# A change to a kernel

A Trainium2 kernel in raw Bass. Each change is traced through the code before it is run; then its result is given, and at the end why.

## The inputs

From the reference program:

~~~python
kernel_name = 'mk_adaln_attn_ffn_d1_seqx_r8_38d985'
~~~

The reference program's inputs, by name, type and shape:

~~~text
x: float32 [128, 32, 512]
itok_B_0_15: int32 [128]
itok_B_3_7: int32 [128]
L0_cond_weights: float32 [16, 32, 32]
L0_attn_w_qkv: float32 [1536, 512]
L0_attn_q_ln_w: float32 [512]
L0_attn_q_ln_b: float32 [512]
L0_attn_k_ln_w: float32 [512]
L0_attn_k_ln_b: float32 [512]
L0_attn_w_out: float32 [512, 512]
L0_cond2_weight: float32 [8, 512, 512]
L0_ffn_gate_w: float32 [512, 8]
L0_ffn_up_w: float32 [512, 1024]
L0_ffn_down_w: float32 [1024, 512]
L0_ffn_fc1_w: float32 [512, 256]
L0_ffn_fc2_w: float32 [256, 512]
L0_ffn_expert_w: float32 [256, 256]
L0_ffn_ln_gamma: float32 [512]
L0_ffn_ln_beta: float32 [512]
~~~

## The kernel

This version passes the check below. Parts that the changes do not touch are left out, as marked.

~~~python
from contextlib import ExitStack
import numpy as np
import concourse.bass as bass
from concourse import mybir
F32 = mybir.dt.float32
F32R = mybir.dt.float32r
BF16 = mybir.dt.bfloat16
I32 = mybir.dt.int32
U16 = mybir.dt.uint16
ALU = mybir.AluOpType
ACT = mybir.ActivationFunctionType
AX = mybir.AxisListType
P = 128
BATCHES, SEQ, DM = 128, 32, 512
TOKENS = BATCHES * SEQ
BPT = P // SEQ
TILES = TOKENS // P
KC = DM // P
HEADS, HD = 32, 16
HPC = P // HD
HG = HEADS // BPT
# ... lines 22 to 24 left out
VD = HD + 1
VW = BPT * VD
# ... lines 27 to 29 left out
INNER = 1024
FC = INNER // P
# ... lines 32 to 34 left out
GROUP = 4
GROUPS = TILES // GROUP
UP_CHUNKS = KC * INNER // DM
ROUTE_CHUNKS = KC
CHUNKS = UP_CHUNKS + ROUTE_CHUNKS + FC
# ... lines 40 to 46 left out
C_IDENT = C_BIAS + HEADS * SEQ
# ... lines 48 to 55 left out
def head_order():
    n = np.arange(HEADS).reshape(KC, ROWS, HPR)
# ... lines 58 to 61 left out
def constants():
# ... lines 63 to 65 left out
    m = np.arange(1, HEADS + 1, dtype=np.float32) * np.float32(8 / HEADS)
# ... lines 67 to 80 left out
def program(nc, x, style_ids, adapter_ids, style_w, wqkv, wo, qk_ln, w2, w_up, w_down, fc1t, expert,
# ... lines 82 to 87 left out
    ffn_parts = [nc.dram_tensor(f"ffn_{n}", [CHUNKS, P, DM], F32, kind="Internal").ap() for n in ("high", "low")]
# ... lines 89 to 94 left out
    def overlaid(name, shape, dt=F32):
        with ExitStack() as stack:
            return tiles_in(stack)(name, shape, dt)
    def psum(name, shape, dt=F32):
        return top.enter_context(nc.psum_tensor(name, shape, dt))
    def sem(name):
        return top.enter_context(nc.semaphore(name))
    cst = sb("cst", [P, C_SIZE])
    ident = cst[:, C_IDENT:C_WMASK]
    bias = cst[:, C_BIAS:C_IDENT].rearrange("p (h k) -> p h k", h=HEADS)
# ... lines 105 to 129 left out
    early_route = overlaid("early_route", [P, 2, DM])
# ... lines 131 to 133 left out
    asb = tiles_in(att)
    wqkv_hi = asb("wqkv_hi", [P, 3, KC, DM], F32R)
    wqkv_lo = asb("wqkv_lo", [P, 3, KC, DM], F32R)
    h_hi = [asb(f"h_hi{i}", [P, KC, P], F32R) for i in range(2)]
    h_lo = [asb(f"h_lo{i}", [P, KC, P], F32R) for i in range(2)]
    xt = [asb(f"xt{i}", [P, DM]) for i in range(4)]
    qn = [asb(f"qn{i}", [P, DM]) for i in range(2)]
    kn = [asb(f"kn{i}", [P, DM]) for i in range(2)]
    style_rows = [asb(f"style_rows{i}", [P, SEQ]) for i in range(XR)]
    style_bd = [asb(f"style_bd{i}", [P, BPT, SEQ]) for i in range(2)]
    vf = [asb(f"vf{i}", [P, DM]) for i in range(2)]
    q_hi = asb("q_hi", [P, KC, P], BF16)
    q_lo = asb("q_lo", [P, KC, P], BF16)
    wo_hi = asb("wo_hi", [P, BPT, DM], F32R)
    wo_lo = asb("wo_lo", [P, BPT, DM], F32R)
    v_hl = [asb(f"v_hl{i}", [P, 2, HEADS, VD], BF16) for i in range(VR)]
# ... lines 150 to 153 left out
    ids_col = psb("ids_col", [P, 1], I32)
    style_col = psb("style_col", [P, 1], I32)
    idr = psb("idr", [P, BATCHES])
    idc = psb("idc", [P, 1])
    stylec = psb("stylec", [P, 1])
    keyr = psb("keyr", [P, BATCHES])
    keyc = psb("keyc", [P, 1])
    before = psb("before", [P, BATCHES])
    after = psb("after", [P, BATCHES])
# ... lines 163 to 165 left out
    at_rank = psb("at_rank", [P, BATCHES])
    style_of = psb("style_of", [P, SEQ])
    row_of = psb("row_of", [P, SEQ])
    within = psb("within", [P, 1])
    within_i = psb("within_i", [P, 1], I32)
    place_i = psb("place_i", [P, 1], I32)
    place = psb("place", [P, 1])
    first = psb("first", [P, 1])
    earlier = psb("earlier", [P, 1])
    slot_no = psb("slot_no", [P, 1])
    column = psb("column", [P, 1])
    onehot = psb("onehot", [P, SLOTS * BPT])
    scaled = psb("scaled", [P, TILES])
    table_f = [psb(f"table_f{i}", [P, SLOTS]) for i in range(4)]
    prep.close()
    k_hl = asb("k_hl", [P, 2, KC * P], BF16)
    probsT = asb("probsT", [P, HEADS * SEQ])
# ... lines 183 to 188 stand in the diff
    xt.append(asb("xt6", [P, DM]))
    stats = [asb(f"stats{i}", [P, 2, 6]) for i in range(2)]
    mean_var = [asb(f"mean_var{i}", [P, 2, 2]) for i in range(2)]
    var_eps = [asb(f"var_eps{i}", [P, 2]) for i in range(2)]
    neg_mean = [asb(f"neg_mean{i}", [P, 2]) for i in range(2)]
    rstd = [asb(f"rstd{i}", [P, 2]) for i in range(2)]
    shift = [asb(f"shift{i}", [P, 2]) for i in range(2)]
    row_max = asb("row_max", [P, HEADS])
    recip = asb("recip", [P, 2, 4, BPT])
    on = asb("on", [P, BPT, HG, HD])
    o_hi = asb("o_hi", [P, BPT, P], F32R)
    o_lo = asb("o_lo", [P, BPT, P], F32R)
    xt.append(asb("xt7", [P, DM]))
    x1t = [asb(f"x1t{i}", [P, DM]) for i in range(2)]
    att.close()
    TOK = GROUP * P
    u_hi, u_lo = [None] * FC, [None] * FC
    def u_tiles(chunks, parts=("u_hi", "u_lo")):
# ... lines 207 to 209 left out
    up_hi = sb("up_hi", [P, UP_CHUNKS, DM], F32R)
    u_tiles(range(4), ("u_hi",))
    up_lo = sb("up_lo", [P, UP_CHUNKS, DM], F32R)
# ... lines 213 to 215 left out
    y_words = [overlaid("y_words0", [P, KC, TOK])]
# ... lines 217 to 220 left out
    y_words.append(overlaid("y_words1", [P, KC, TOK]))
    yT_lo.append(sb("yT_lo1", [P, KC, TOK], F32R))
    route_hi = sb("route_hi", [P, ROUTE_CHUNKS, DM], F32R)
    route_lo = sb("route_lo", [P, ROUTE_CHUNKS, DM], F32R)
    sb("pad", [P, 160])
    down_hi = sb("down_hi", [P, FC, DM], F32R)
    down_lo = sb("down_lo", [P, FC, DM], F32R)
    u_tiles(range(5, FC))
# ... lines 229 to 238 left out
    fsb = tiles_in(first_y)
    planes = fsb("planes", [P, 2, TOK], U16)
    y_word = fsb("y_word", [P, TOK])
    y_high = fsb("y_high", [P, TOK], F32R)
    y_low = fsb("y_low", [P, TOK], F32R)
    first_y.close()
    total = [sb(f"total{i}", [P, DM]) for i in range(2)]
    ot = [sb(f"ot{i}", [P, DM]) for i in range(2)]
    rounding = ExitStack()
    rsb = tiles_in(rounding)
    w_low = rsb("w_low", [P, DM], F32R)
    w_high = rsb("w_high", [P, DM], F32R)
    rounding.close()
    last_k = ExitStack()
    k_last = tiles_in(last_k)("k_last", [P, 2, KC * P], BF16)
    last_k.close()
    x1g = [sb(f"x1g{i}", [P, DM]) for i in range(2)]
# ... lines 256 to 261 stand in the diff
    s_stage = [sem(f"s_stage{i}") for i in range(4)]
    s_whi, s_wlo = sem("s_whi"), sem("s_wlo")
    s_t = sem("s_t")
    s_tp = sem("s_tp")
    s_tables = sem("s_tables")
    STEP_AT_RANK, STEP_FIRST, STEP_ONEHOT = 9, 21, 24
    a_x = [sem(f"a_load{i}") for i in range(XR)]
    a_rows = [sem(f"a_rows{i}") for i in range(XR)]
    a_store = [sem(f"a_store{i}") for i in range(2)]
    names = ("style", "h", "hhi", "hlo", "pq", "pk", "pv", "cq", "ck", "bn", "aggr", "eps", "neg", "rstd", "shift",
             "qn", "kn", "tq", "tk", "qT", "kT", "qhi", "qlo", "khi", "klo", "kx", "cv", "vhi",
             "vlo", "vx", "s", "sb", "max", "sub", "exp", "pT", "phi", "plo", "o", "rec",
             "on", "ot", "ohi", "olo", "r", "x1", "ones", "zero")
    A = {n: sem(f"a_{n}") for n in names}
    PER = {"bn": 2, "sb": 2, "on": 2, "kx": 16 * HPR, "vx": 16 * BPT}
    T = TILES
    LAG = 6
    LAST = T - LAG - 1
    EARLY = 5
    SHORT = 4
    def slot_up(m):
        return LAST + 1 + 2 * m
    def slot_down(m):
        return LAST + 2 + 2 * m
    def upto(e, name, i):
        if i >= 0:
            e.wait_ge(A[name], PER.get(name, 1) * (i + 1))
    r_raw, r_high, r_bank, r_low, r_kept = (sem(f"r_{n}") for n in ("raw", "high", "bank", "low", "kept"))
    m_gate, m_ghi, m_glo = sem("m_gate"), sem("m_ghi"), sem("m_glo")
    m_up = [sem("m_up_low"), sem("m_up_high")]
    m_route, m_down = sem("m_route"), sem("m_down")
    p_in, p_word, p_high, p_low, p_kept = (sem(f"p_{n}") for n in ("in", "word", "high", "low", "kept"))
    p_back = [sem("p_back0"), sem("p_back1")]
    d_wl = sem("d_wl")
    d_zero, d_w2, d_x = sem("d_zero"), sem("d_w2"), [sem("d_x0"), sem("d_x1")]
    d_y = [sem("d_y0"), sem("d_y1")]
    d_t, d_tc, d_tl, d_m, d_mc = sem("d_t"), sem("d_tc"), sem("d_tl"), sem("d_m"), sem("d_mc")
    d_whi, d_wlo = sem("d_whi"), sem("d_wlo")
    f_ln, f_y = sem("f_ln"), sem("f_y")
    f_x1 = [sem(f"f_res{i}") for i in range(2)]
    f_out = [sem(f"f_out{i}") for i in range(2)]
    fn = ("word", "hi", "lo", "g", "gc", "gt", "gtc", "log", "best", "w", "u", "relu", "act", "uhi", "ulo", "rp", "dr", "route",
          "tot", "bn", "aggr", "eps", "rstd", "gam", "bet", "res")
    S = {n: sem(f"f_{n}_") for n in fn}
    def words(m, c):
        return y_words[m % 2][:, c, :]
    def halves(word, n):
        return word.bitcast(U16)[:, n::2]
    def first_up(m):
        return 0 if m else EARLY
    def turns(m, f):
        return (f - 2,) if m and 0 <= f - 2 < KC else ()
    def slot_at(m):
        return (1, 3) if m else (5, 6)
    def k_bank(t):
        return B4 if t < 3 else B5
    def route_bank(c):
        return pair[:, 0, :] if c == 0 else B7
    def last_slot(m):
        return min((BPT * GROUP * (m + 1) - 1 + (ADAPTERS - 1) * (BPT - 1)) // BPT, SLOTS - 1)
    with nc.Block() as block:
# ... lines 323 to 331 stand in the diff
                e.dma_start(stage[n][:, :, :], wqkv[:, n] if n < 3 else wo).then_inc(s_stage[n], 16)
            load_stage(0)
            e.dma_start(fc2_sb[:, :, :], fc2).then_inc(s_fc2, 16)
            load_stage(1)
            e.wait_ge(a_x[0], 16)
            load_stage(2)
            e.dma_start(qkln[:, :], qk_ln).then_inc(s_qkln, 16)
            e.dma_start(cst[:, 0:C_WMASK], consts[:, 0:C_WMASK]).then_inc(s_masks, 16)
            load_stage(3)
            def store_route(c):
                e.wait_ge(s_routec, c + 1)
                e.dma_start(route_rows[:, c, :], route_f[c][:, :]).then_inc(s_kept, 16)
            store_route(0)
            e.dma_start(gate_raw[:, :, :], gate).then_inc(m_gate, 16)
            e.wait_ge(s_tables, 2)
            def load_w2(s):
                if s:
                    e.wait_ge(d_wl, s)
                adapter = e.value_load(slot_adapter[0:1, s:s + 1], min_val=0, max_val=ADAPTERS - 1)
                e.dma_start(w2t[:, :, :].rearrange("p (o c) n -> p o (c n)", o=1),
                            w2[:, bass.ds(adapter, 1), :]).then_inc(d_w2, 16)
            def load_chunk(n):
                if n:
                    e.wait_ge(r_kept, 32 * n)
                if n < UP_CHUNKS:
                    half = DM * (n % 2)
                    src = w_up[:, n // 2, half:half + DM]
                elif n < UP_CHUNKS + ROUTE_CHUNKS:
                    e.wait_ge(s_kept, 16 * KC)
                    src = route_rows[:, n - UP_CHUNKS, :]
                else:
                    src = w_down[:, n - UP_CHUNKS - ROUTE_CHUNKS, :]
# ... lines 364 to 398 left out
            def load_back(m, part, first_, last_):
                e.wait_ge(p_kept, 32 * (KC * m + last_))
                dst = (yT_hi, yT_lo)[part][m][:, first_:last_, :]
                e.dma_start(dst.bitcast(F32), y_parts[part][KC * m + first_:KC * m + last_].rearrange("c p n -> p c n")) \
                    .then_inc(p_back[m], 16)
# ... lines 404 to 407 left out
            def spread_k(t):
# ... lines 409 to 412 left out
                for h in range(HPR):
                    e.dma_start(kx[h::HPR, h, :, :], src[h::HPR, :, :]).then_inc(A["kx"], 16)
            def spread_v(t):
# ... lines 416 to 418 left out
                for b in range(BPT):
                    rows = slice(SEQ * b, SEQ * b + SEQ)
                    e.dma_start(vx[rows, b, :, :, :], v_hl[t % VR][rows, :, :, :]).then_inc(A["vx"], 16)
            def store_x1(t):
                upto(e, "x1", t)
                e.dma_start(x1_rows[P * t:P * t + P, :], x1t[t % 2][:, :]).then_inc(a_store[t % 2], 16)
            for i in range(T - 1):
# ... lines 426 to 431 left out
                if 0 <= i - 5 < CHUNKS:
# ... lines 433 to 437 left out
                if 0 <= i - 4 < CHUNKS:
                    load_chunk(i - 4)
                if i >= 5:
                    load_w2(i - 5)
                if i == 1:
                    e.wait_ge(A["ones"], 2 * VR)
                    e.wait_ge(A["zero"], 2)
                if i >= 1:
                    spread_k(i - 1)
            spread_v(T - 4)
            store_x1(T - 6)
            upto(e, "x1", T - 6)
            load_back(0, 0, 0, 3)
            keep_planes(EARLY_GROUPS * KC - 1)
            upto(e, "tq", T - 2)
            load_back(0, 1, 0, 1)
# ... lines 454 to 460 stand in the diff
            load_back(0, 1, 3, 4)
            spread_v(T - 3)
            store_x1(T - 5)
            load_back(0, 0, 3, 4)
# ... lines 465 to 478 stand in the diff
                    for n in range(2):
                        e.wait_ge(a_store[n], 16 * (T // 2))
                    e.wait_ge(r_kept, 32 * CHUNKS)
                    upto(e, "kx", T - 1)
                for n in range(GROUP * m, GROUP * m + 2):
# ... lines 484 to 489 stand in the diff
                load_x1(GROUP * m + 3)
                if m + 2 < GROUPS:
                    load_y(m + 2)
        @block.tensor
        def _(e):
            def style(t):
                e.wait_ge(a_x[t % XR], 16 * (t // XR + 1))
                upto(e, "style", t)
                upto(e, "x1", t - 6)
                upto(e, "hlo", t - 1)
                for c in range(KC):
                    m = e.matmul(B6[:, P * c:P * c + P], xt[t % XR][:, P * c:P * c + P],
                                 style_bd[t % 2][:, :, :].rearrange("p j d -> p (j d)"), start=True, stop=True)
                m.then_inc(A["h"], 1)
            def project(t, n, into, name):
                upto(e, "hlo", t)
                e.wait_ge(s_wlo, n + 1)
# ... lines 507 to 512 left out
            def values(t):
                upto(e, "phi", t)
                upto(e, "plo", t)
                upto(e, "vx", t)
# ... lines 517 to 519 left out
                for g in range(HG):
                    dst = pair[:, g // 4, VW * (g % 4):VW * (g % 4) + VW]
                    for k, (a, n) in enumerate(((p_hi, 0), (p_lo, 0), (p_hi, 1))):
                        for j in range(BPT):
                            h = BPT * g + j
                            m = e.matmul(dst[SEQ * j:SEQ * j + SEQ, :], a[:, SEQ * h:SEQ * h + SEQ],
                                         vx[:, :, n, h, :], start=(k == 0), stop=(k == 2),
                                         skip_group_check=True)
                m.then_inc(A["o"], 1)
            def turn_values(t):
                upto(e, "on", t)
                upto(e, "olo", t - 1)
                if t:
                    e.wait_ge(r_low, min(t, CHUNKS))
# ... lines 534 to 536 left out
                m.then_inc(A["ot"], 1)
            def out_project(t):
                upto(e, "olo", t)
                if t == 0:
                    e.wait_ge(s_wlo, 4)
                upto(e, "hlo", min(t + 5, T - 1))
                upto(e, "x1", t - 1)
# ... lines 544 to 548 left out
            def turn_qk(t, src, done, into, name):
                upto(e, done, t)
                e.wait_ge(s_masks, 16)
# ... lines 552 to 554 left out
            def scores(t):
                for n in ("qhi", "qlo", "kx"):
                    upto(e, n, t)
                upto(e, "on", t - 2)
                for c in range(KC):
                    for k, (a, n) in enumerate(((q_hi, 0), (q_lo, 0), (q_hi, 1))):
                        for j in range(BPT):
                            q = slice(SEQ * j, SEQ * j + SEQ)
                            for g in range(ROWS):
                                rows = slice(RP * g, RP * g + RP)
                                m = e.matmul(pair[q, g, P * c:P * c + P], a[rows, c, q],
                                             kx[rows, :, n, P * c + SEQ * j:P * c + SEQ * j + SEQ],
                                             start=(k == 0), stop=(k == 2), skip_group_check=True)
                m.then_inc(A["s"], 1)
            def turn_slot(s, into):
# ... lines 570 to 572 left out
                elif s <= LAST:
# ... lines 574 to 614 left out
            def gate_products(m):
                y_ready(m)
                e.wait_ge(m_glo, 1)
                if m:
                    e.wait_ge(S["gc"], m)
                for c in range(KC):
                    w = gate_hl[:, c, :, :].rearrange("p a n -> p (a n)")
                    for n, y in enumerate((yT_hi, yT_lo)):
                        k = e.matmul(B4[0:2 * EXPERTS, :], w, y[m % 2][:, c, :],
                                     start=(c == 0 and n == 0), stop=(c == KC - 1 and n == 1))
                k.then_inc(S["g"], 1)
# ... lines 626 to 633 left out
            def up(m, f):
                n = FC * m + f
# ... lines 636 to 638 left out
                    e.wait_ge(m_up[0], 64)
                    e.wait_ge(d_mc, LAST + 1)
                if n == KC:
                    e.wait_ge(m_up[1], 32)
                if n >= 2:
                    e.wait_ge(S["relu"], n - 1)
                if m and f == 1 and slot_down(m - 1) < SLOTS:
                    e.wait_ge(d_mc, slot_down(m - 1) + 1)
                cols = slice(P * (f % KC), P * (f % KC) + P)
                for c in range(KC):
                    w = UP_CHUNKS // KC * c + f // KC
                    for k, (a, b) in enumerate(((up_hi, yT_hi), (up_hi, yT_lo), (up_lo, yT_hi))):
                        i = e.matmul((B2, B3)[n % 2], a[:, w, cols], b[m % 2][:, c, :],
                                     start=(c == 0 and k == 0), stop=(c == KC - 1 and k == 2))
                i.then_inc(S["u"], 1)
            def down(m, t):
                n = GROUP * m + t
# ... lines 656 to 662 stand in the diff
                    e.wait_ge(d_mc, slot_up(m) + 1)
                for c in range(KC):
                    for k, (a, b) in enumerate(((yT_hi, route_hi), (yT_hi, route_lo), (yT_lo, route_hi))):
                        i = e.matmul((B6, B7)[n % 2], a[m % 2][:, c, toks], b[:, c, :],
                                     start=(c == 0 and k == 0), stop=(c == KC - 1 and k == 2))
                i.then_inc(S["rp"], 1)
                for f in range(FC):
                    if t == 0:
                        e.wait_ge(S["ulo"], FC * m + f + 1)
                    for k, (a, b) in enumerate(((u_hi, down_hi), (u_hi, down_lo), (u_lo, down_hi))):
                        i = e.matmul(pair[:, n % 2, :], a[f][:, toks], b[:, f, :],
                                     start=(f == 0 and k == 0), stop=(f == FC - 1 and k == 2))
                i.then_inc(S["dr"], 1)
            e.wait_ge(s_t, STEP_AT_RANK)
            for j in range(BPT):
                q = slice(SEQ * j, SEQ * j + SEQ)
                e.matmul(B2[q, 0:TILES], cst[:, C_VAL:C_COL], at_rank[:, j::BPT], start=True, stop=True)
# ... lines 680 to 702 left out
            def project_v(i):
                if i == 0:
                    e.wait_ge(s_tables, 2)
# ... lines 706 to 777 left out
            gate_products(0)
            for m in range(GROUPS):
                ahead = m + 1 < GROUPS
                for f in range(first_up(m), FC):
                    up(m, f)
                    if m == 0 and f == EARLY:
                        turn_gates(0)
                    if f == slot_at(m)[0] and slot_up(m) < SLOTS:
                        if m == 0:
                            upto(e, "x1", T - 1)
                        else:
                            e.wait_ge(S["route"], GROUP * m - 1)
                        turn_slot(slot_up(m), B6)
                    if f == slot_at(m)[1] and slot_up(m) < SLOTS:
                        if m:
                            e.wait_ge(S["route"], GROUP * m)
                        else:
# ... lines 795 to 808 stand in the diff
                        adapt_slot(slot_down(m), B3)
        @block.scalar
        def _(e):
            def slot_in(s, bank_):
                e.wait_ge(d_t, s + 1)
                if s:
                    e.wait_ge(d_m, s)
                e.activation(xgT_hi[:, :], bank_, ACT.Copy).then_inc(d_tc, 1)
            def high_w2(s):
                e.wait_ge(d_w2, 16 * (s + 1))
                if s:
                    e.wait_ge(d_m, s)
                e.activation(w2_hi[:, :, :], w2t[:, :, :], ACT.Copy).then_inc(d_whi, 1)
            def slot_out(s, bank_):
                e.wait_ge(d_m, s + 1)
                if s == 0:
                    e.wait_ge(s_kept, 16 * KC)
# ... lines 826 to 835 left out
            def fetch(ready, dst, part, first_, count):
                e.dma_start(dst.bitcast(F32), ffn_parts[part][first_:first_ + count].rearrange("c p n -> p c n")) \
                    .then_inc(ready, 16)
# ... lines 839 to 863 left out
            def gates_out(m):
                e.wait_ge(S["g"], m + 1)
                if m:
                    e.wait_ge(S["gt"], m)
                e.activation(gates[:, :], B4[0:2 * EXPERTS, :], ACT.Copy).then_inc(S["gc"], 1)
# ... lines 869 to 875 left out
            def high_o(t):
                upto(e, "ot", t)
# ... lines 878 to 923 left out
            def high_k(t, at, dst):
                upto(e, "kT", t)
                if t < T - 1:
                    upto(e, "kx", t - 1)
                else:
                    e.wait_ge(r_kept, 32 * CHUNKS)
                e.activation(dst[:, 0, :], at, ACT.Copy).then_inc(A["khi"], 1)
            def high_v(t):
                upto(e, "cv", t)
                upto(e, "vx", t - VR)
                e.activation(v_hl[t % VR][:, 0, :, 0:HD],
                             vf[t % 2][:, :].rearrange("p (h d) -> p h d", h=HEADS),
# ... lines 936 to 942 left out
            for i in range(T - 1):
# ... lines 944 to 954 left out
                if 0 <= i - 5 < CHUNKS:
# ... lines 956 to 984 left out
            def high_u(n):
                e.wait_ge(S["act"], n + 1)
                e.activation(u_hi[n % FC][:, :], act[n % 2][:, :], ACT.Copy).then_inc(S["uhi"], 1)
# ... lines 988 to 994 left out
            e.wait_ge(r_kept, 32 * CHUNKS)
# ... lines 996 to 1021 left out
            relu(0)
            square(0)
            high_u(0)
            fetch_up(m_up[1], 0, 1, 8)
            fetch_up(m_up[1], 1, 1, 8)
            relu(1)
            square(1)
            high_u(1)
            soft_exp(T - 1)
            high_o(T - 2)
            high_probs(T - 1)
            upto(e, "x1", T - 3)
            fetch(m_down, down_hi[:, :, :], 0, UP_CHUNKS + ROUTE_CHUNKS, FC)
            relu(2)
            square(2)
            high_u(2)
            upto(e, "plo", T - 1)
# ... lines 1039 to 1051 stand in the diff
            gates_out(0)
            for m in range(GROUPS):
                ahead = m + 1 < GROUPS
                up_slot, down_slot = slot_up(m) < SLOTS, slot_down(m) < SLOTS
                for f in range(first_up(m), FC):
                    n = FC * m + f
                    if f == slot_at(m)[0] + 1 and up_slot:
                        slot_in(slot_up(m), B6)
                    if f == slot_at(m)[1] + 1 and up_slot:
                        slot_out(slot_up(m), B7)
                    relu(n)
                    if ahead:
                        for c in turns(m, f):
                            join_y(m + 1, c)
# ... lines 1066 to 1077 stand in the diff
                    slot_in(slot_down(m), B2)
                for t in range(GROUP):
                    n = GROUP * m + t
                    e.wait_ge(S["rp"], n + 1)
                    e.wait_ge(S["w"], m + 1)
                    if n >= 2:
                        e.wait_ge(S["res"], n - 1)
                    e.activation(total[n % 2][:, :], (B6, B7)[n % 2], ACT.Identity,
# ... lines 1086 to 1091 stand in the diff
        def _(e):
            def clip(t, src, dst, name):
                e.tensor_scalar(dst, src, CLIP, -CLIP, ALU.min, ALU.max).then_inc(A[name], 1)
            def low_chunk(n):
                e.wait_ge(r_high, n + 1)
                e.wait_ge(r_bank, n + 1)
                e.tensor_tensor(w_low[:, :], B4, w_high[:, :].bitcast(F32), ALU.subtract).then_inc(r_low, 1)
            def low_slot(s, bank_):
                e.wait_ge(d_tc, s + 1)
                if s:
                    e.wait_ge(d_m, s)
                e.tensor_tensor(xgT_lo[:, :], bank_, xgT_hi[:, :].bitcast(F32), ALU.subtract).then_inc(d_tl, 1)
            def bias_max(t):
                upto(e, "s", t)
                upto(e, "pT", t - 1)
                for n in range(2):
                    h = slice(16 * n, 16 * n + 16)
# ... lines 1109 to 1118 left out
            def low_k(t, at, dst):
                upto(e, "khi", t)
                if t < T - 1:
                    upto(e, "kx", t - 1)
                e.tensor_tensor(dst[:, 1, :], at, dst[:, 0, :], ALU.subtract).then_inc(A["klo"], 1)
            def divide(t):
# ... lines 1125 to 1128 left out
                upto(e, "ot", t - 1)
# ... lines 1130 to 1134 left out
            def add_x(t):
                upto(e, "r", t)
                if t >= 2:
                    e.wait_ge(a_store[t % 2], 16 * (t // 2))
                e.tensor_tensor(x1t[t % 2][:, :], B6, xt[t % XR][:, :], ALU.add).then_inc(A["x1"], 1)
# ... lines 1140 to 1163 left out
                upto(e, "pv", t - 2)
                e.tensor_tensor(h_lo[t % 2][:, :, :], B6.rearrange("p (c t) -> p c t", c=KC),
                                h_hi[t % 2][:, :, :].bitcast(F32), ALU.subtract).then_inc(A["hlo"], 1)
            def turn_probs(t):
                upto(e, "exp", t)
                upto(e, "plo", t - 1)
                e.transpose(probsT[:, :], probs[:, :, :].rearrange("p h k -> p (h k)")).then_inc(A["pT"], 1)
            def low_o(t):
                upto(e, "ohi", t)
                upto(e, "r", t - 1)
                e.tensor_tensor(o_lo[:, :, :].rearrange("p j (b q) -> p j b q", b=BPT),
                                B4.rearrange("p (b j q) -> p j b q", b=BPT, j=BPT),
                                o_hi[:, :, :].bitcast(F32).rearrange("p j (b q) -> p j b q", b=BPT),
                                ALU.subtract).then_inc(A["olo"], 1)
            steps = [0]
            def step(i):
                i.then_inc(s_t, 1)
# ... lines 1181 to 1197 stand in the diff
            step(e.tensor_scalar(row_of[:, :], spread, 0.0, sorted_row[:, 0:1], ALU.mult, ALU.add))
            e.wait_ge(s_tp, 1)
            step(e.tensor_scalar(table_f[0][:, 0:TILES], B2[:, 0:TILES], ABSENT, pmod, ALU.add, ALU.add))
            step(e.tensor_scalar(table_f[1][:, 0:TILES], B3[:, 0:TILES], float(SEQ), pmod, ALU.mult, ALU.add))
            e.tensor_copy(tile_rows[:, :], table_f[0][:, 0:TILES])
            e.tensor_copy(style_idx[:, :], table_f[1][:, 0:TILES]).then_inc(s_tables, 1)
            step(e.tensor_scalar(after[:, :], keyr[:, :], keyc[:, 0:1], None, ALU.is_gt))
            step(e.tensor_scalar(same[:, :], idr[:, :], idc[:, 0:1], None, ALU.is_equal))
            step(e.tensor_tensor(same[:, :], same[:, :], before[:, :], ALU.mult))
            step(e.tensor_reduce(within[:, :], same[:, :], AX.X, ALU.add))
            step(e.tensor_copy(within_i[:, :], within[:, :]))
            step(e.tensor_scalar(place_i[:, :], within_i[:, :], BPT - 1, None, ALU.bitwise_and))
            step(e.tensor_copy(place[:, :], place_i[:, :]))
            step(e.tensor_scalar(first[:, :], place[:, :], 0.0, None, ALU.is_equal))
            assert steps[0] == STEP_FIRST
            def low_weights(n):
# ... lines 1214 to 1224 stand in the diff
            step(e.scalar_tensor_tensor(column[:, :], slot_no[:, :], float(BPT), place[:, :],
                                        ALU.mult, ALU.add))
            step(e.tensor_scalar(onehot[:, :], cst[:, C_SLOT:C_VAL], column[:, 0:1], None, ALU.is_equal))
            assert steps[0] == STEP_ONEHOT
            low_h(0)
            low_weights(1)
            e.wait_ge(s_tp, 3)
            step(e.tensor_scalar(table_f[2][:, :], B5[:, 0:SLOTS], ABSENT, pmod, ALU.add, ALU.add))
            step(e.tensor_copy(table_f[3][0:1, :], B7[0:1, 0:SLOTS]))
# ... lines 1234 to 1241 stand in the diff
            def take_q(t):
                upto(e, "pq", t)
                upto(e, "tq", t - 2)
                clip(t, B2, qn[t % 2][:, :], "cq")
            def take_k(t):
                upto(e, "pk", t)
                upto(e, "tk", t - 2)
                clip(t, B3, kn[t % 2][:, :], "ck")
            def take_v(t):
                upto(e, "pv", t)
                upto(e, "vhi", t - 2)
                upto(e, "vlo", t - 2)
                clip(t, B5, vf[t % 2][:, :], "cv")
            def aggregate(t):
                upto(e, "bn", t)
                for n in range(2):
                    m = e.bn_aggr(mean_var[t % 2][:, n, :], stats[t % 2][:, n, :])
                m.then_inc(A["aggr"], 1)
            for i in range(T - 1):
                if i >= 3:
                    turn_probs(i - 3)
                if i >= 4:
                    divide(i - 4)
                take_q(i)
# ... lines 1266 to 1273 stand in the diff
                    low_planes(i - T + 8)
                take_k(i)
# ... lines 1276 to 1281 stand in the diff
                    low_o(i - 4)
                if i >= SHORT:
                    low_h(i + 1)
                if i >= 2:
                    bias_max(i - 2)
                if i >= 1:
                    low_q(i - 1, B3)
# ... lines 1289 to 1296 stand in the diff
                                    ALU.subtract).then_inc(m_glo, 1)
            def square(n):
                e.wait_ge(S["relu"], n + 1)
                e.tensor_tensor(act[n % 2][:, :], act[n % 2][:, :], act[n % 2][:, :], ALU.mult) \
                    .then_inc(S["act"], 1)
            turn_probs(T - 4)
            divide(T - 5)
            take_q(T - 1)
            stats_of(T - 1, 0, qn, "cq")
            low_planes(EARLY_GROUPS * KC - 1)
            take_k(T - 1)
            stats_of(T - 1, 1, kn, "ck")
            aggregate(T - 1)
            take_v(T - 1)
            low_slot(LAST, B7)
            low_o(T - 5)
            low_k(T - 2, B5, k_hl)
# ... lines 1314 to 1336 left out
            for m in range(GROUPS):
                for f in range(first_up(m), FC):
                    if f == slot_at(m)[0] + 1 and slot_up(m) < SLOTS:
                        low_slot(slot_up(m), B6)
                    square(FC * m + f)
                    if m + 1 < GROUPS:
# ... lines 1343 to 1346 left out
                for t in range(GROUP):
# ... lines 1348 to 1351 left out
                    e.wait_ge(f_x1[b], 16 * (n // 2 + 1))
                    e.tensor_tensor(x1g[b][:, :], x1g[b][:, :], lnw[:, 1, :], ALU.add).then_inc(S["bet"], 1)
                    e.wait_ge(S["route"], n + 1)
                    e.wait_ge(S["dr"], n + 1)
                    e.tensor_tensor(total[b][:, :], total[b][:, :], pair[:, b, :], ALU.add) \
                        .then_inc(S["tot"], 1)
                    e.wait_ge(S["tot"], n + 1)
                    e.bn_stats(fstats[:, :], total[b][:, :]).then_inc(S["bn"], 1)
                    e.wait_ge(S["bn"], n + 1)
                    e.bn_aggr(fmv[b][:, :], fstats[:, :]).then_inc(S["aggr"], 1)
                    e.wait_ge(S["aggr"], n + 1)
                    e.scalar_tensor_tensor(total[b][:, :], total[b][:, :], fmv[b][:, 0:1], lnw[:, 0, :],
                                           ALU.subtract, ALU.mult).then_inc(S["gam"], 1)
                    e.wait_ge(S["gam"], n + 1)
                    e.wait_ge(S["bet"], n + 1)
                    e.wait_ge(S["rstd"], n + 1)
                    if n >= 2:
# ... lines 1369 to 1375 stand in the diff
            def style(t):
                upto(e, "h", t - 2)
                e.wait_ge(a_rows[t % XR], 16 * (t // XR + 1))
                e.tensor_tensor(style_bd[t % 2][:, :, :],
                                style_rows[t % XR][:, :].rearrange("p (o d) -> p o d", o=1)
                                .broadcast_to([P, BPT, SEQ]),
                                cst[:, C_WMASK:C_ROW].rearrange("p (j d) -> p j d", j=BPT), ALU.mult) \
                    .then_inc(A["style"], 1)
            def rows(idx, i):
                return bass.IndirectOffsetOnAxis(ap=idx[:, i:i + 1], axis=0)
            def gather_x(t):
                upto(e, "x1", t - XR)
                e.indirect_dma_start(out=xt[t % XR][:, :], out_offset=None, in_=x, in_offset=rows(tile_rows, t)) \
                    .then_inc(a_x[t % XR], 16)
            def gather_style(t):
                e.indirect_dma_start(out=style_rows[t % XR][:, :], out_offset=None, in_=style_w,
                                     in_offset=rows(style_idx, t)).then_inc(a_rows[t % XR], 16)
            def gather_slot(s):
                last = min(s, T - 1)
                for n in (last, last - 1):
                    if n >= 0:
                        e.wait_ge(a_store[n % 2], 16 * (n // 2 + 1))
# ... lines 1398 to 1408 left out
            def store(n):
                e.wait_ge(S["res"], n + 1)
                e.indirect_dma_start(out=out, out_offset=bass.IndirectOffsetOnAxis(
                    ap=tile_rows[:, n:n + 1], axis=0), in_=ot[n % 2][:, :], in_offset=None) \
# ... lines 1413 to 1415 left out
            for n in range(VR):
                for k in range(2):
                    e.memset(v_hl[n][:, k, :, HD:VD], 1.0 - k).then_inc(A["ones"], 1)
            e.wait_ge(d_zero, 2)
            e.wait_ge(s_tables, 1)
# ... lines 1421 to 1429 left out
            def subtract_max(t):
                upto(e, "max", t)
                e.tensor_tensor(probs[:, :, :], probs[:, :, :],
                                row_max[:, :].rearrange("p (h o) -> p h o", o=1)
                                .broadcast_to([P, HEADS, SEQ]), ALU.subtract).then_inc(A["sub"], 1)
# ... lines 1435 to 1456 left out
            def low_v(t):
                upto(e, "vhi", t)
                upto(e, "vx", t - VR)
                e.tensor_tensor(v_hl[t % VR][:, 1, :, 0:HD],
                                vf[t % 2][:, :].rearrange("p (h d) -> p h d", h=HEADS),
                                v_hl[t % VR][:, 0, :, 0:HD], ALU.subtract).then_inc(A["vlo"], 1)
            for i in range(T):
                upto(e, "o", i - 4)
                if i > LAG:
                    scatter_slot(i - LAG - 1)
                if i == 1:
                    e.wait_ge(s_wlo, 3)
                if i == 3:
                    e.wait_ge(s_wlo, 4)
                    e.wait_ge(s_tables, 2)
                if i + 3 < T:
                    gather_x(i + 3)
# ... lines 1474 to 1479 stand in the diff
                    low_probs(i - 3)
                reciprocals(i)
                if i >= LAG:
                    low_probs(i - 3)
                if i >= LAG - 1:
                    upto(e, "s", i - 2)
                    gather_slot(i - LAG + 1)
# ... lines 1487 to 1492 stand in the diff
                e.wait_ge(S["uhi"], n + 1)
                e.tensor_tensor(u_lo[n % FC][:, :], act[n % 2][:, :], u_hi[n % FC][:, :].bitcast(F32), ALU.subtract) \
                    .then_inc(S["ulo"], 1)
            low_probs(T - 3)
            subtract_max(T - 2)
            upto(e, "o", T - 3)
            scatter_slot(LAST)
            low_probs(T - 2)
            subtract_max(T - 1)
            low_u(0)
            low_u(1)
            low_probs(T - 1)
            low_u(2)
            low_w2(slot_up(0))
            low_u(3)
            gather_slot(LAST + 2)
            low_u(4)
            for m in range(GROUPS):
                up_slot, down_slot = slot_up(m) < SLOTS, slot_down(m) < SLOTS
                for f in range(first_up(m), FC):
                    if m and f == 0:
                        e.wait_ge(S["dr"], GROUP * m)
                    low_u(FC * m + f)
                    if f == slot_at(m)[1] + (1 if m == 0 else 0) and slot_up(m) + 2 < SLOTS:
                        gather_slot(slot_up(m) + 2)
                    if f == (5 if m else 7) and up_slot:
                        scatter_slot(slot_up(m))
# ... lines 1520 to 1523 left out
                for t in range(GROUP):
# ... lines 1525 to 1533 left out
                    if t == 1:
                        if down_slot:
                            scatter_slot(slot_down(m))
                        if slot_up(m + 1) < SLOTS:
                            low_w2(slot_up(m + 1))
# ... lines 1539 to 1544 left out
def kernel(x, itok_B_0_15, itok_B_3_7, L0_cond_weights, L0_attn_w_qkv, L0_attn_q_ln_w, L0_attn_q_ln_b,
# ... lines 1546 to 1552 left out
    of_heads = lambda v: v.reshape(HEADS, HD, DM)[heads].reshape(DM, DM)
    wq, wk, wv = a(L0_attn_w_qkv).reshape(3, DM, DM)
    wqkv = np.stack([wq[features], wk[features], of_heads(wv)])
    arrays = {
        "x": a(x).reshape(TOKENS, DM),
        "style_ids": a(itok_B_0_15).reshape(1, BATCHES),
        "adapter_ids": a(itok_B_3_7).reshape(1, BATCHES),
        "style_w": a(L0_cond_weights).reshape(STYLES * SEQ, SEQ),
        "wqkv": wqkv.reshape(3, DM, KC, P).transpose(3, 0, 2, 1),
        "wo": a(L0_attn_w_out).reshape(DM, HEADS, HD)[:, heads].reshape(DM, HG, BPT, HD)
# ... lines 1563 to 1584 left out
~~~

## The check

Each version is built for the chip and then run in the instruction-level simulator with its race detector on. The run must end, and the outputs must be finite and agree with the reference within bounds. A version can fail by a data race, a semaphore race, a deadlock, NaN or inf, wrong values, a read of memory that it has not written, or a refusal by the build. The simulator fills memory that was never written with NaN and refuses most reads of bytes that still belong to an earlier tile.

## Change 1, to the kernel above

~~~diff
--- before.py
+++ after.py
@@ -183,6 +183,7 @@
     kx = asb("kx", [P, HPR, 2, KC * P], BF16)
     probs = asb("probs", [P, HEADS, SEQ])
     xt += [asb(f"xt{i}", [P, DM]) for i in (4, 5)]
+    vx_words = overlaid("vx_words", [P, BPT * HEADS * VD])
     vx = asb("vx", [P, BPT, 2, HEADS, VD], BF16)
     p_hi = asb("p_hi", [P, HEADS * SEQ], BF16)
     p_lo = asb("p_lo", [P, HEADS * SEQ], BF16)
@@ -256,6 +257,7 @@
     w_raw = x1g[0]
     lnw = cst[:, C_BIAS:C_IDENT].rearrange("p (a n) -> p a n", a=2)
     route_f = [early_route[:, 0, :], early_route[:, 1, :], total[0], total[1]]
+    s_style = sem("s_style")
     s_cst, s_ids, s_masks, s_qkln = sem("s_cst"), sem("s_ids"), sem("s_masks"), sem("s_qkln")
     s_fc1, s_fc2, s_lat, s_latc = sem("s_fc1"), sem("s_fc2"), sem("s_lat"), sem("s_latc")
     s_route, s_routec, s_kept = sem("s_route"), sem("s_routec"), sem("s_kept")
@@ -323,9 +325,9 @@
         @block.sync
         def _(e):
             for dst, src in ((ids_row[:, :], adapter_ids.broadcast_to([P, BATCHES])),
-                             (ids_col[:, :], adapter_ids.rearrange("o b -> b o")),
-                             (style_col[:, :], style_ids.rearrange("o b -> b o"))):
+                             (ids_col[:, :], adapter_ids.rearrange("o b -> b o"))):
                 e.dma_start(dst, src).then_inc(s_ids, 16)
+            e.dma_start(style_col[:, :], style_ids.rearrange("o b -> b o")).then_inc(s_style, 16)
             for dst, src in ((ex_sb, expert), (fc1_sb, fc1t)):
                 e.dma_start(dst[:, :, :], src).then_inc(s_fc1, 16)
             def load_stage(n):
@@ -454,7 +456,6 @@
             upto(e, "tk", T - 2)
             load_back(0, 1, 2, 3)
             spread_k(T - 2)
-            load_w2(slot_up(0))
             upto(e, "tq", T - 1)
             load_back(0, 1, 1, 2)
             upto(e, "tk", T - 1)
@@ -465,14 +466,12 @@
             spread_k(T - 1)
             spread_v(T - 2)
             store_x1(T - 4)
+            load_w2(slot_up(0))
             spread_v(T - 1)
             store_x1(T - 3)
             upto(e, "sb", T - 1)
             e.dma_start(cst[:, C_BIAS:C_IDENT], ffn_ln.broadcast_to([P, 2 * DM])).then_inc(f_ln, 16)
             store_x1(T - 2)
-            upto(e, "r", T - 1)
-            load_back(1, 0, 0, KC)
-            load_back(1, 1, 0, KC)
             store_x1(T - 1)
             for m in range(GROUPS):
                 if m == 0:
@@ -484,6 +483,10 @@
                     load_x1(n)
                 if slot_down(m) < SLOTS:
                     load_w2(slot_down(m))
+                if m == 0:
+                    upto(e, "r", T - 1)
+                    load_back(1, 0, 0, KC)
+                    load_back(1, 1, 0, KC)
                 if slot_up(m + 1) < SLOTS:
                     load_w2(slot_up(m + 1))
                 load_x1(GROUP * m + 2)
@@ -656,7 +659,7 @@
                 toks = slice(P * t, P * t + P)
                 if n == 0:
                     e.wait_ge(m_route, 32)
-                    e.wait_ge(m_down, 32)
+                    e.wait_ge(m_down, 48)
                 if n >= 2:
                     e.wait_ge(S["tot"], n - 1)
                 if t == 1 and slot_up(m) < SLOTS:
@@ -795,14 +798,16 @@
                             upto(e, "qhi", T - 1)
                             upto(e, "qlo", T - 1)
                         adapt_slot(slot_up(m), B7)
-                if ahead:
+                if ahead and m:
                     gate_products(m + 1)
                 if slot_down(m) < SLOTS:
                     e.wait_ge(S["relu"], FC * m + FC - 1)
                     turn_slot(slot_down(m), B2)
                 for t in range(GROUP):
                     down(m, t)
-                    if ahead and t == 0:
+                    if m == 0 and t == 1:
+                        gate_products(1)
+                    if ahead and t == (0 if m else 2):
                         turn_gates(m + 1)
                     if t == 0 and slot_down(m) < SLOTS:
                         e.wait_ge(S["relu"], FC * m + FC)
@@ -1039,13 +1044,16 @@
             upto(e, "vx", T - 1)
             fetch(m_route, route_hi[:, :, :], 0, UP_CHUNKS, ROUTE_CHUNKS)
             fetch(m_route, route_lo[:, :, :], 1, UP_CHUNKS, ROUTE_CHUNKS)
+            upto(e, "o", T - 1)
+            upto(e, "x1", T - 2)
+            fetch(m_down, down_lo[:, 0:FC - 1, :], 1, UP_CHUNKS + ROUTE_CHUNKS, FC - 1)
             high_w2(slot_up(0))
             relu(3)
             high_o(T - 1)
             square(3)
             high_u(3)
-            upto(e, "x1", T - 2)
-            fetch(m_down, down_lo[:, :, :], 1, UP_CHUNKS + ROUTE_CHUNKS, FC)
+            upto(e, "ot", T - 1)
+            fetch(m_down, down_lo[:, FC - 1:FC, :], 1, CHUNKS - 1, 1)
             relu(4)
             square(4)
             high_u(4)
@@ -1066,12 +1074,12 @@
                             high_y(m + 1, c)
                     if n == EARLY:
                         upto(e, "x1", T - 1)
-                        for k in range(2):
-                            e.wait_ge(a_store[k], 16 * (T // 2))
+                    elif EARLY < n < FC:
+                        e.wait_ge(a_store[n - EARLY - 1], 16 * (T // 2))
                     if m and f == 0:
                         e.wait_ge(S["dr"], GROUP * m)
                     high_u(n)
-                if ahead:
+                if ahead and m:
                     gates_out(m + 1)
                 if down_slot:
                     high_w2(slot_down(m))
@@ -1086,6 +1094,8 @@
                                  scale=weight[m % 2][:, t:t + 1]).then_inc(S["route"], 1)
                     if t == 0 and down_slot:
                         slot_out(slot_down(m), B3)
+                    if m == 0 and t == 1:
+                        gates_out(1)
                     if t == 1 and slot_up(m + 1) < SLOTS:
                         high_w2(slot_up(m + 1))
         @block.vector
@@ -1181,17 +1191,18 @@
                 steps[0] += 1
                 e.wait_ge(s_t, steps[0])
             e.wait_ge(s_cst, 16)
-            e.wait_ge(s_ids, 48)
+            e.wait_ge(s_ids, 32)
             row, col, pmod = cst[:, C_ROW:C_SLOT], cst[:, C_COL:C_COL + 1], cst[:, C_PMOD:C_PMOD + 1]
             step(e.tensor_copy(idr[:, :], ids_row[:, :]))
             step(e.tensor_copy(idc[:, :], ids_col[:, :]))
-            step(e.tensor_copy(stylec[:, :], style_col[:, :]))
             step(e.scalar_tensor_tensor(keyr[:, :], idr[:, :], float(BATCHES), row, ALU.mult, ALU.add))
             step(e.scalar_tensor_tensor(keyc[:, :], idc[:, :], float(BATCHES), col, ALU.mult, ALU.add))
             step(e.tensor_scalar(before[:, :], keyr[:, :], keyc[:, 0:1], None, ALU.is_lt))
             step(e.tensor_reduce(rank[:, :], before[:, :], AX.X, ALU.add))
             step(e.tensor_scalar(at_rank[:, :], row, rank[:, 0:1], None, ALU.is_equal))
             spread = cst[:, C_VAL:C_COL]
+            e.wait_ge(s_style, 16)
+            step(e.tensor_copy(stylec[:, :], style_col[:, :]))
             step(e.tensor_scalar(style_of[:, :], spread, 0.0, stylec[:, 0:1], ALU.mult, ALU.add))
             assert steps[0] == STEP_AT_RANK
             step(e.tensor_scalar(sorted_row[:, :], rank[:, :], float(SEQ), -ABSENT, ALU.mult, ALU.add))
@@ -1214,11 +1225,6 @@
                 e.wait_ge(s_whi, n + 1)
                 hi, dst = (wqkv_hi[:, n], wqkv_lo[:, n]) if n < 3 else (wo_hi[:, :, :], wo_lo[:, :, :])
                 e.tensor_tensor(dst, stage[n][:, :, :], hi.bitcast(F32), ALU.subtract).then_inc(s_wlo, 1)
-            def finish_start():
-                e.wait_ge(s_masks, 16)
-                e.wait_ge(s_wlo, 4)
-                e.wait_ge(s_tables, 2)
-                e.memset(vx[:, :, :, :, :], 0.0).then_inc(A["zero"], 1)
             low_weights(0)
             e.wait_ge(s_tp, 2)
             step(e.scalar_tensor_tensor(slot_no[:, :], B4[:, 0:1], -1.0, first[:, :], ALU.add, ALU.add))
@@ -1234,8 +1240,6 @@
             step(e.tensor_copy(slot_rows[:, :], table_f[2][:, :]))
             e.tensor_copy(slot_adapter[:, :], table_f[3][0:1, :]).then_inc(s_tables, 1)
             low_weights(2)
-            e.wait_ge(s_wlo, 3)
-            e.memset(kx[:, :, :, :], 0.0).then_inc(A["zero"], 1)
             def stats_of(t, n, b, name):
                 upto(e, name, t)
                 e.bn_stats(stats[t % 2][:, n, :], b[t % 2][:, :]).then_inc(A["bn"], 1)
@@ -1266,8 +1270,6 @@
                 if i < SHORT:
                     low_h(i + 1)
                 stats_of(i, 0, qn, "cq")
-                if i == 0:
-                    low_weights(3)
                 if 0 <= i - 5 < CHUNKS:
                     low_chunk(i - 5)
                 if i >= T - 8:
@@ -1276,6 +1278,8 @@
                 stats_of(i, 1, kn, "ck")
                 aggregate(i)
                 take_v(i)
+                if i == 0:
+                    low_weights(3)
                 if i >= LAG:
                     low_slot(i - LAG, B7)
                 if i >= 4:
@@ -1289,8 +1293,6 @@
                     low_k(i - 1, k_bank(i - 1), k_hl)
                 if i >= 4:
                     add_x(i - 4)
-                if i == 0:
-                    finish_start()
                 if i == 2:
                     e.wait_ge(m_ghi, 1)
                     e.tensor_tensor(gate_hl[:, :, 1, :], gate_raw[:, :, :], gate_hl[:, :, 0, :].bitcast(F32),
@@ -1369,7 +1371,7 @@
                         e.wait_ge(f_out[b], 16 * (n // 2))
                     e.scalar_tensor_tensor(ot[b][:, :], total[b][:, :], frstd[b][:, 0:1], x1g[b][:, :],
                                            ALU.mult, ALU.add).then_inc(S["res"], 1)
-                    if t == 0 and m + 1 < GROUPS:
+                    if t == (0 if m else 2) and m + 1 < GROUPS:
                         gate_weights(m + 1)
         @block.gpsimd
         def _(e):
@@ -1474,6 +1476,9 @@
                     gather_style(i + 3)
                 if i < SHORT:
                     style(i + 2)
+                if i == 0:
+                    e.wait_ge(s_wlo, 3)
+                    e.memset(kx[:, :, :, :].bitcast(F32), 0.0).then_inc(A["zero"], 1)
                 if i >= LAG:
                     low_w2(i - LAG)
                 if 3 <= i < LAG:
@@ -1487,6 +1492,11 @@
                 if i >= 2:
                     subtract_max(i - 2)
                 low_v(i)
+                if i == 0:
+                    e.wait_ge(s_masks, 16)
+                    e.wait_ge(s_wlo, 4)
+                    e.wait_ge(s_tables, 2)
+                    e.memset(vx_words[:, :], 0.0).then_inc(A["zero"], 1)
                 if i >= SHORT and i + 2 < T:
                     style(i + 2)
             def low_u(n):
~~~

### Trace

1. Hunks in order.
 - `vx_words`: F32 overlay at the address that `vx` takes next.
 - New semaphore `s_style`; `style_col`'s load leaves `s_ids`.
 - Sync: `load_w2(slot_up(0))` moves later; both `load_back(1, ...)` calls move into the m = 0 trip.
 - Tensor: `m_down` wait 32 → 48; `gate_products(1)` goes after down(0,1), and `turn_gates(1)` after down(0,2).
 - Scalar: the `down_lo` fetch is split 7 + 1 and its first part is earlier; the `a_store` waits go to n = 6 and n = 7; `gates_out(1)` goes to t = 1.
 - Vector: `s_ids` 32; the `stylec` copy moves; both memsets are removed; `low_weights(3)` goes after `take_v(0)`; `gate_weights(1)` goes to t = 2.
 - GpSimd: both memsets are added.

2. `vx_words` size. 4·32·17·4 = 8704 bytes; `vx` is 4·2·32·17·2 = 8704. `overlaid` frees its tile on return and `vx` is allocated next, so the spans coincide. The memset covers all of `vx` with zero bits, which are also bf16 zeros. `kx[...].bitcast(F32)` turns a last dimension of 512 into 256. GpSimd writes SBUF only, which is legal.

3. `s_style`. Two DMAs remain on `s_ids`, total 32, and the vector waits 32. `stylec` is read after `s_style` ≥ 16. Steps before the assertion: idr, idc, keyr, keyc, before, rank, at_rank, stylec, style_of = 9 = `STEP_AT_RANK`. The tensor's wait of 9 still covers `at_rank`. Printed semaphores come to about 152 with XR = 8, below the 256 on the core, of which some are reserved.

4. Does the GpSimd `kx` memset start before earlier owners of those bytes are done? Its wait is `s_wlo` ≥ 3. The increment comes from vector `low_weights(2)`, issued after the `slot_adapter` copy and all table steps. VectorE is strict FIFO per the Trainium skill on PSUM, though overlapping pipelines make visibility between its own ops a separate matter. The chained `step` waits finish nearly every earlier op. Any preceding unwaited op stands ahead, in that FIFO, of the subtract that increments. `kx` begins 6144 bytes past the start of the prep tiles, whose full sizes need left-out lines. The removed vector memset had the same wait at the same point.

5. `vx` memset. The removed `finish_start` waited `s_masks` 16, `s_wlo` 4 and `s_tables` 2; the new one waits the same three. The old place also followed vector waits on pq, pk and pv of tile 0. `low_weights(3)` now follows `take_v(0)`, so `s_wlo` = 4 carries those too. Consumers: sync at i = 1 waits `A["zero"]` ≥ 2 before `spread_k(0)`; both increments now come from GpSimd.

6. Can GpSimd's i = 0 trip hang? The `kx` memset needs `s_wlo` 3, reached before the vector loop. `low_v(0)` needs `vhi`, hence `take_v(0)`. The `vx` memset needs `low_weights(3)`, which the vector issues right after `take_v(0)`, without anything GpSimd does later. Sync loads stage 3 before its loop. No cycle appears.

7. `down_lo` early fetch. Which attention tiles lie under it? Full addresses need left-out lines. Attention sizes put `xt6`, small statistics, `row_max`, `recip`, `on` after `p_lo`. Is `recip` under the first seven chunks, unprotected by `upto(e, "o", T - 1)`? On the printed multiples of 2048 plus the 640-byte pad, chunk edges fall at 640 modulo 2048. `xt6` ends at VR·2176 + 512, so at 1152 modulo 2048 for VR = 5. An edge then lies inside `xt6`, and the following 2048 bytes hold the statistics, `recip` and part of `on`. That fits the last chunk, which waits `ot` T−1. The first seven then hold `vx`, `p_hi`, `p_lo`, and part of `xt6`, covered by `o` T−1 and `x1` T−2. Consistent, though the base is not fully printed.

8. `m_down`: `down_hi` 16 + seven chunks 16 + one chunk 16 = 48, the exact wait.

9. Scalar now waits `o` T−1 and `x1` T−2 before `relu(3)` and `high_o(T - 1)`. Does the producer need either? `values(T-1)` needs phi, plo and vx of T−1. The early `up(0,4)` needs `relu` ≥ 3, given by `relu(2)`, already issued. Early squares run on scalar itself. `x1` T−2 needs `ohi` T−2, issued earlier as `high_o(T - 2)`. The vector tail is left out; nothing printed puts `low_o(T-1)` before `add_x(T-2)`.

10. `a_store` split. With that layout `u` 5 ends before `x1t[0]`, `u` 6 reaches only into `x1t[0]`, and `u` 7 spans `x1t[0]` and `x1t[1]`, if the unprinted `u_tiles` goes chunk by chunk. n = 6 waits `a_store[0]` and n = 7 `a_store[1]`, each 256 = 16 stores; `low_u` follows `uhi`. This agrees with the split.

11. Sync order. `load_w2(26)` waits `d_wl` ≥ 26, from TensorE's `adapt_slot(25)`, ahead of its `values(T-1)`. `spread_v(T-1)` follows, feeding `o` T−1, and only then `high_w2(26)`. `load_w2(27)` waits `d_wl` ≥ 27, from TensorE's `adapt_slot(slot_up(0), B7)`, which needs nothing from `load_back(1)`.

12. Gates for m = 1. Tensor: down 0, slot 27, down 1, products into B4, down 2, turn. Scalar t = 1: route(1) needs `rp` 2 and `w` 1, then `gates_out(1)` waits `g` 2; `turn_gates(1)` can follow. Vector: res(2) needs `dr` 3 from down(0,2), then `gate_weights(1)`. down(0,3) waits `tot` ≥ 2, already met. `w` = 2 is needed only at m = 1, t = 0. down uses B6, B7 and pair; slot 27 uses B2 and B3; B4 is separate and its wait on `gc` ≥ 1 remains.

13. Weighing. Counts, waits and orders close on the printed lines. The riskiest access is the early `down_lo` fetch over retiring attention tiles, closed by `upto(e, "o", T - 1)`, `upto(e, "x1", T - 2)` and, for the last chunk, `upto(e, "ot", T - 1)`; a race there would be the likeliest failure if the hidden layout differs. The forecast is a pass.

Verdict before the run: it passes the check (chance of passing: 79 in 100).

### Result

The version read memory that it had not written, or went out of bounds.

~~~text
RuntimeError: Attempt to read data for sbuf tensor vx (id: 104) accessed memory that's potentially conflicting with
  - vx_words (line 92, 
~~~

## Trying a fix

The message refuses a read through `vx` because its bytes conflict with `vx_words`; it is cut after "line 92", likely the allocation of `vx_words`. That overlay has 4·32·17·4 = 8704 bytes per partition, the same span as `vx` with 4·2·32·17·2. The change's `e.memset(vx_words[:, :], 0.0)` makes the whole span belong to `vx_words`. `spread_v` then writes through `vx` only the blocks `vx[rows, b, :, :, :]` on 32 partitions each, while `values` reads `vx[:, :, n, h, :]` over all partitions. The zeros off those blocks still belong to `vx_words`. The repair has to write them through `vx` itself. A plain `bitcast` cannot pair the last dimension of 17, so the dimensions are flattened first. The `kx` memset already goes through `kx`, so it needs no repair.

~~~diff
--- before.py
+++ after.py
@@ -184,5 +184,4 @@
     probs = asb("probs", [P, HEADS, SEQ])
     xt += [asb(f"xt{i}", [P, DM]) for i in (4, 5)]
-    vx_words = overlaid("vx_words", [P, BPT * HEADS * VD])
     vx = asb("vx", [P, BPT, 2, HEADS, VD], BF16)
     p_hi = asb("p_hi", [P, HEADS * SEQ], BF16)
@@ -1497,5 +1496,6 @@
                     e.wait_ge(s_wlo, 4)
                     e.wait_ge(s_tables, 2)
-                    e.memset(vx_words[:, :], 0.0).then_inc(A["zero"], 1)
+                    e.memset(vx[:, :, :, :, :].rearrange("p b n h d -> p (b n h d)").bitcast(F32), 0.0) \
+                        .then_inc(A["zero"], 1)
                 if i >= SHORT and i + 2 < T:
                     style(i + 2)
~~~

The flattened view has 4352 bf16 elements, an even count, and becomes 2176 F32 words covering all of `vx`. The memset stays on GpSimd with the same waits and increment, and the allocation of `vx` keeps its address. The zeros now belong to `vx`, so the matmul reads are allowed. The rearrange is of a contiguous tile and should merge. What remains is a fault the early stop hid, above all in the `down_lo` fetch or the split `a_store` waits. Chance of passing: 82 in 100.

The patched version was refused by the build.

~~~text
AssertionError: exact_div: 17 is not divisible by 2
  line 1592, in kernel: program(nc, **aps)
  line 1375, in program: @block.gpsimd
  line 1498, in _: e.memset(vx[:, :, :, :, :].rearrange("p b n h d -> p (b n h d)").bitcast(F32), 0.0) \
~~~

### A second try, on top of the first

The first try named the right cause, but its patch fell short: the build refused it, so the repaired reads were never run. The message says that 17 is not divisible by 2, and it stops at the patched `e.memset(vx[:, :, :, :, :].rearrange(...).bitcast(F32), 0.0)`. The flattened view has 4352 elements, yet the number divided is `VD` = 17, the last dimension with which `asb("vx", ...)` allocates the tile. The cast thus likely works from the allocated shape, not from the rearranged view. That also fits `kx`, allocated with a last dimension of 512. The repair can allocate the same 8704 bytes with an even last dimension, which 4·2·32·17 = 4352 is, derive the five-dimensional `vx` as a view, and cast the flat tile. One tensor then carries both the zeros and the DMA blocks.

~~~diff
--- before.py
+++ after.py
@@ -184,5 +184,6 @@
     probs = asb("probs", [P, HEADS, SEQ])
     xt += [asb(f"xt{i}", [P, DM]) for i in (4, 5)]
-    vx = asb("vx", [P, BPT, 2, HEADS, VD], BF16)
+    vx_flat = asb("vx", [P, BPT * 2 * HEADS * VD], BF16)
+    vx = vx_flat[:, :].rearrange("p (b n h d) -> p b n h d", b=BPT, n=2, h=HEADS)
     p_hi = asb("p_hi", [P, HEADS * SEQ], BF16)
     p_lo = asb("p_lo", [P, HEADS * SEQ], BF16)
@@ -1496,6 +1497,5 @@
                     e.wait_ge(s_wlo, 4)
                     e.wait_ge(s_tables, 2)
-                    e.memset(vx[:, :, :, :, :].rearrange("p b n h d -> p (b n h d)").bitcast(F32), 0.0) \
-                        .then_inc(A["zero"], 1)
+                    e.memset(vx_flat[:, :].bitcast(F32), 0.0).then_inc(A["zero"], 1)
                 if i >= SHORT and i + 2 < T:
                     style(i + 2)
~~~

The cast now divides 4352 by 2 and gives 2176 words. Size, address and order of the bytes stay, and the view keeps the indices that `spread_v` and `values` use. Zeros and reads belong to one tensor, which closes the first message. A left-out line that needs `vx` as a tile rather than a view could refuse. The early `down_lo` fetch and the `a_store` split have not yet been shown to hold, so some doubt remains. Chance of passing: 82 in 100.

The patched version passed the check.

The run confirms that the flat allocation builds and that its reads through the view are accepted; it was not run on a chip. The patch only quiets the check: the same zeros go to the same bytes under the same waits. It gives up nothing but the overlay, and the memset stays on GpSimd in F32 words. That the cast follows the allocated shape remains an inference. The early `down_lo` fetch passed only as part of the whole, and no other printed memset needs mending.

## Why change 1 failed

The rule is the check's own: most reads of bytes that still belong to an earlier tile are refused, even where address and contents are right. Before the change the vector engine's `e.memset(vx[:, :, :, :, :], 0.0)` zeroed the tile under its own name, so the blocks that no DMA fills belonged to `vx` as well. By the printed waits a chip should read the same zeros either way: sync waits on `A["zero"]` at i = 1, and `values` waits on `A["vx"]`, which `spread_v` raises. The calls of `spread_v` inside sync's loop are left out, so that they come after the wait at i = 1 is read from the calls after the loop.

The trace in hindsight. Step 2 closed the new buffer with "the spans coincide" and "The memset covers all of `vx` with zero bits". Equal addresses and bits were taken as enough, although the check's text already refuses most reads of bytes that belong to an earlier tile.

Step 5 followed the memset only as far as sync's wait before `spread_k(0)` and counted increments; it never reached `spread_v` or `values`. It did not set the region written by the one against the region read by the other, both printed. The neighbouring `kx[:, :, :, :].bitcast(F32)` keeps its own tensor, and that contrast went unused.

Step 13 named the `down_lo` fetch as the riskiest access; the patched version keeps that fetch unchanged and passes.

To carry over. When a clear is moved to a second tensor overlaid on the first, compare the region later written under the reader's own tensor with the region read; most reads of any part filled only through the other tensor are refused, however exact the address match.
